# A change to a kernel

A Trainium2 kernel in raw Bass. Each change is traced through the code before it is run; then its result is given, and at the end why.

## The inputs

From the reference program:

~~~python
kernel_name = 'mk_flamingo_gated_d1_seqx_r8_35eb1a'
~~~

The reference program's inputs, by name, type and shape:

~~~text
x: float32 [32, 128, 128]
ctx_1024: float32 [32, 128, 128]
g_xattn: float32 [1]
g_ffn: float32 [1]
L0_ffn_in_proj_w: float32 [384, 128]
L0_ffn_in_proj_b: float32 [384]
L0_ffn_out_proj_w: float32 [128, 128]
L0_ffn_out_proj_b: float32 [128]
L0_ffn_gate_w: float32 [8, 128]
L0_ffn_gate_b: float32 [8]
L0_ffn_expert_w: float32 [8, 128, 128]
L0_ffn_expert_b: float32 [8, 128]
L0_ffn_ln1_w: float32 [128]
L0_ffn_ln1_b: float32 [128]
L0_ffn_ln2_w: float32 [128]
L0_ffn_ln2_b: float32 [128]
~~~

## The kernel

This version passes the check below. Parts that the changes do not touch are left out, as marked.

~~~python
from contextlib import ExitStack
import numpy as np
import concourse.bass as bass
from concourse import mybir
ALU = mybir.AluOpType
ACT = mybir.ActivationFunctionType
AX_X = mybir.AxisListType.X
F32 = mybir.dt.float32
BF16 = mybir.dt.bfloat16
P = 128
B = 32
H = 16
D = P // H
HS = H // 2
NE = 8
HALF = NE // 2
G = 2
W = G * P
GROUPS = B // G
TILES = G * 4
HEADS = 4
# ... lines 22 to 26 left out
STACK = SLOTS + 1
LAG = 13
AV_LAG = LAG + 2
# ... lines 30 to 38 stand in the diff
DRAIN = LAST_TILE + 1
DRAINS = 8
WHOLE = PAIRED // 4 - 2
# ... lines 42 to 44 left out
SCALE = float(D) ** -0.5
EPS = 1e-5
MASKED = -1e30
def gated_block_kernel(nc, x, ctx_in, g_x, g_f, wq_t, wk_t, wv_t, wo_t, bq, bk, bv, bo,
# ... lines 49 to 51 left out
    with es:
        def sb(name, shape, dt=F32):
            return es.enter_context(nc.sbuf_tensor(name, shape, dt))
        def sem(name):
            return es.enter_context(nc.semaphore(name))
        idf = sb("idf", [P, P])
# ... lines 58 to 71 left out
        x_all = sb("x_all", [P, B, P]); c_all = sb("c_all", [P, B, P])
        xn2_all = sb("xn2_all", [P, B, P]); att_all = c_all
        qk = [sb(f"qk{i}", [P, HS, 2, W], BF16) for i in range(RING)]
        krow = sb("krow", [P, W], BF16)
        qrow = [sb(f"qrow{i}", [P, W], BF16) for i in range(2)]
        vaug = [sb(f"vaug{i}", [P, G, H, 48]) for i in range(RING)]
# ... lines 78 to 81 left out
        txr = sb("txr", [P, 2 * W])
        r32 = sb("r32", [P, 2 * W])
        part = [sb(f"part{i}", [P, 2 * PARTS, W], BF16) for i in range(2)]
        nm = [sb(f"nm{i}", [P, H]) for i in range(2)]
        mr = [sb(f"mr{i}", [P, H]) for i in range(2)]
        mst = [[sb(f"mst{y}{i}", [P, P], BF16) for i in range(2)] for y in range(2)]
# ... lines 88 to 94 stand in the diff
        st_bank = [ps(f"st_bank{i}", [P, 512]) for i in range(2)]
        u_bank = [ps(f"u_bank{i}", [P, 512]) for i in range(2)]
        t_bank = ps("t_bank", [P, 512])
        m_bank = ps("m_bank", [P, 512])
        m_bank_b = m_bank[:, :].bitcast(BF16)
        c_idf = sem("identity_loaded"); c_idb = sem("small_identity_loaded"); c_gates = sem("gates_loaded")
        c_tanh = sem("tanh_ready"); c_half = sem("exponent_set"); c_two = sem("expert_bias_zeroed")
        c_mst = sem("max_stacks_set"); c_low = [sem(f"lower_set{i}") for i in range(RING)]; c_val = [sem(f"value_columns_set{i}") for i in range(RING)]
        c_late = sem("later_constants_loaded"); c_l2 = sem("last_norm_gated"); c_w = sem("weights_permuted")
        c_zero = sem("rows_zeroed"); c_mz = sem("max_stacks_zeroed"); c_rows = sem("constant_rows_set"); c_krow = sem("constant_rows_stacked")
        x_in = [sem(f"x_loaded{i}") for i in range(AHEAD)]
        stat = sem("stats"); rstd_s = sem("rstd_steps"); ln = sem("ln_applied"); ln2 = sem("ln_second_applied"); perm = sem("context_permuted")
        rope = sem("rope_steps"); vx = sem("x_values"); vy = sem("y_values")
        tr = sem("transposed"); txr_s = sem("y_inputs_t_copied"); proj = sem("y_qk_projected")
        vproj = sem("y_v_projected"); h0_s = sem("high_parts"); r_s = sem("rests_of_high")
        h1_s = sem("middle_parts"); h2_s = sem("low_parts")
        stk = [sem(f"stacks_written{i}") for i in range(RING)]; sc = sem("scores"); mx = sem("maxima")
# ... lines 112 to 118 stand in the diff
        def in_y(u):
            return GROUPS <= u < UNITS
        def is_seq(q):
            return 0 <= q < SEQS
# ... lines 123 to 128 stand in the diff
        def one(t, q):
            return t[:, q % B, :]
        def stacked(u):
            return 16 * STACK * (u // RING + 1)
        def high_parts(u):
            return u + 1 if u < GROUPS else 2 * (u + 1) - GROUPS
        def rows_done(u):
            return (u + 1) * G if u < GROUPS else GROUPS * G + u - GROUPS + 1
        def row(sp, dst, src, semaphore):
            n = src.shape[0]
            sp.dma_start(dst, src.rearrange("(o n) -> o n", o=1).broadcast_to([dst.shape[0], n])
                         ).then_inc(semaphore, 16)
        def value_columns(engine, i):
            engine.memset(vaug[i][:, :, :, :], 0.0).then_inc(c_low[i], 1)
            engine.wait_ge(c_low[i], 1)
            engine.memset(vaug[i][:, :, :, 16 + D:17 + D], 1.0).then_inc(c_val[i], 1)
        def load_one(queue, u, dst, src):
            queue.dma_start(pair(dst, u), pair(src.rearrange("b s d -> s b d"), u)).then_inc(x_in[u % AHEAD], 16)
# ... lines 147 to 151 left out
        def later_constants(sp, first, end):
# ... lines 153 to 157 left out
            for i in range(first, end):
# ... lines 159 to 167 left out
                elif i == LATER - 1:
                    sp.dma_start(ebs[NE:G * NE, P:W], exp_b).then_inc(c_late, 16)
# ... lines 170 to 183 left out
            return qk[(q // G) % RING][SLOTS:P:8, :, 0, (q % G) * P:(q % G + 1) * P]
        def transposed_bank(m):
# ... lines 186 to 194 stand in the diff
                if 0 <= u < UNITS:
                    if u >= RING:
                        sp.wait_ge(st, (u - RING + 1) * TILES)
                    sp.dma_start(qk[u % RING][SLOTS:P:8, :, 0, :], qrow[in_y(u)][:, :]).then_inc(stk[u % RING], 16)
                    sp.wait_ge(h0_s, high_parts(u))
# ... lines 200 to 205 left out
                if AHEAD <= s + 7 < GROUPS:
# ... lines 207 to 212 left out
            sp.wait_ge(mts_s, SEQS)
            sp.wait_ge(mrow[q % 2], 16 * (q // 2))
            sp.dma_start(max_row(q), mts[q % 2][:, :]).then_inc(mrow[q % 2], 16)
        def pool_attention(pool, early):
            def deviation(u):
                pool.wait_ge(stat, (u + 1) * 4)
                if u >= 2:
                    pool.wait_ge(ln, rows_done(u - 2))
                by = 1.0 / SCALE ** 2 if in_x(u) else 1.0
                pool.tensor_scalar(ve[u % 2][:, :], mv[u % 2][:, :, 1], by, EPS * by,
                                   ALU.mult, ALU.add).then_inc(rstd_s, 1)
                pool.wait_ge(rstd_s, u * 2 + 1)
                pool.tensor_tensor(rstd[u % 2][:, :], ve[u % 2][:, :], mhalf[:, :], ALU.pow).then_inc(rstd_s, 1)
            def second_row(u):
                pool.wait_ge(rstd_s, u * 2 + 2)
                pool.tensor_scalar(one(xn2_all, u * G + 1), one(x_all, u * G + 1), mv[u % 2][:, 1, 0:1],
                                   rstd[u % 2][:, 1:2], ALU.subtract, ALU.mult).then_inc(ln2, 1)
# ... lines 230 to 235 left out
            def rotate(u, step):
# ... lines 237 to 255 left out
            def add_attention_bias(u):
                pool.wait_ge(tr, u + 1)
                pool.tensor_tensor(pair(xn2_all, u), pair(xn2_all, u), bob[:, :].unsqueeze(1).broadcast_to([P, G, P]),
                                   ALU.add).then_inc(biased, 1)
            def middle_part(u):
                pool.wait_ge(r_s, high_parts(u))
                pool.tensor_scalar(part[u % 2][:, 1:2 * PARTS:PARTS, :], r32[:, :].rearrange("c (o t) -> c o t", o=2), 1.0, 0.0,
                                   ALU.mult, ALU.add).then_inc(h1_s, 1)
            def low_part(u):
                pool.wait_ge(h1_s, u + 1)
                pool.tensor_tensor(part[u % 2][:, 2:2 * PARTS:PARTS, :], r32[:, :].rearrange("c (o t) -> c o t", o=2),
                                   part[u % 2][:, 1:2 * PARTS:PARTS, :], ALU.subtract).then_inc(h2_s, 1)
            def max_split(q):
                b = q % 2
                to = mst[q >= B][b][:, :].rearrange("q (half p hs) -> q half p hs", half=2, hs=HS)
# ... lines 271 to 275 left out
                pool.tensor_scalar(to[:, :, 0, :], whole, 1.0, 0.0, ALU.mult, ALU.add).then_inc(ms, 1)
                pool.wait_ge(ms, 4 * q + 1)
                pool.tensor_tensor(rest, whole, to[:, :, 0, :], ALU.subtract).then_inc(ms, 1)
                pool.wait_ge(ms, 4 * q + 2)
# ... lines 280 to 288 stand in the diff
                    pool.wait_ge(c_late, 16 * LATER)
# ... lines 290 to 321 stand in the diff
        def pe_attention(pe, early):
            def transpose_inputs(u):
                if in_x(u):
                    pe.wait_ge(ln, (u + 1) * G)
                    pe.wait_ge(perm, u + 1)
                    srcs = [xp[u % 2][:, 0, :], xp[u % 2][:, 1, :], cp[u % 2][:, 0, :], cp[u % 2][:, 1, :]]
# ... lines 328 to 337 stand in the diff
            def project(u):
                pe.wait_ge(txr_s, u - GROUPS + 1)
# ... lines 340 to 348 stand in the diff
                rows = slice(64 * half, 64 * half + 64)
                outs = slice(64 * block, 64 * block + 64)
                to = bank[outs, :].rearrange("p (j k) -> p j k", j=HEADS)[:, :, outs]
                pe.matmul(to, idb[rows, rows], mask[rows, rows].unsqueeze(1).broadcast_to([64, HEADS, 64]),
                          start=True, stop=False, skip_group_check=True)
            def product(bank, n, j, keys_first, quarters):
                u, t = divmod(n, TILES)
# ... lines 356 to 362 left out
                for outs in (slice(0, 64), slice(64, P)) if quarters else (slice(0, P),):
                    ins = pe.matmul(to[outs, :], fixed[:, outs], moving,
                                    start=not masked, stop=True, skip_group_check=masked)
                return ins
            def scores(n, m):
# ... lines 368 to 387 left out
                for j in range(HEADS):
                    if n is not None:
                        ins = product(s_bank[n % 2], n, j, False, quarters)
                        if j == HEADS - 1:
                            ins.then_inc(sc, 1)
                    if m is not None:
                        ins = product(st_bank[m % 2], m, j, True, quarters)
                        if j == HEADS - 1:
                            ins.then_inc(st, 1)
            def scores_of_two(m):
# ... lines 398 to 406 left out
                for j in range(HEADS):
                    for half in range(2):
                        ins = product(transposed_bank(m + half), m + half, j, True, True)
                        if j == HEADS - 1:
                            ins.then_inc(st, 1)
            def av(m):
                u, t = divmod(m, TILES)
                b, r, half = t // 4, (t % 4) // 2, t % 2
                pe.wait_ge(ex, m + 1)
                if t == 0:
                    if in_y(u):
                        pe.wait_ge(vy, u - GROUPS + 1)
# ... lines 419 to 425 stand in the diff
                    ins = pe.matmul(u_bank[b][32 * j:32 * j + 32, r * P:(r + 1) * P], v, pt[m % 4][:, j, :],
                                    start=half == 0, stop=half == 1, skip_group_check=True)
                ins.then_inc(av_s, 1)
            def transpose_max(q):
# ... lines 430 to 438 stand in the diff
                    ins = pe.transpose(u_bank[q % 2][:, W + r * P:W + (r + 1) * P], us[q % 2][:, r * P:(r + 1) * P],
                                       idf[:, :])
                ins.then_inc(ut, 1)
            for n in range(FIRST_SLOT, DRAIN):
                s, t = divmod(n, TILES)
                if n == 0:
                    pe.wait_ge(c_krow, 16 * RING)
                    pe.wait_ge(c_idb, 16)
# ... lines 447 to 482 stand in the diff
                if m - 2 < LAST_TILE:
                    av(m - 2)
                    av(m - 1)
        def act_attention(act, early):
            def high_part(u):
                if in_x(u):
                    act.wait_ge(tr, u + 1)
                else:
                    act.wait_ge(proj, u - GROUPS + 1)
                if u >= 2:
                    act.wait_ge(stk[(u - 2) % RING], stacked(u - 2))
                if in_x(u):
                    act.activation(part[u % 2][:, 0:2 * PARTS:PARTS, :],
                                   t_bank[:, :].rearrange("c (o t) -> c o t", o=2), ACT.Copy).then_inc(h0_s, 1)
                else:
                    for o, bias in enumerate((bqsc, bks)):
                        act.activation(part[u % 2][:, PARTS * o, :], t_bank[:, o * W:(o + 1) * W], ACT.Identity,
                                       bias=bias[:, :]).then_inc(h0_s, 1)
            def copy_inputs_t(u):
                act.wait_ge(tr, u + 1)
                if u > GROUPS:
                    act.wait_ge(vproj, u - GROUPS)
                act.activation(txr[:, :], t_bank[:, :], ACT.Copy).then_inc(txr_s, 1)
            def values(u):
                act.wait_ge(x_in[u % AHEAD], 32 * (u // AHEAD + 1))
                if u >= RING:
                    act.wait_ge(av_s, (u - RING + 1) * TILES)
                else:
                    act.wait_ge(c_val[u], 1)
                act.activation(vaug[u % RING][:, :, :, 16:16 + D],
                               pair(c_all, u).rearrange("k b (h d) -> k b h d", d=D), ACT.Copy).then_inc(vx, 1)
# ... lines 514 to 519 left out
            def copy_max(q):
# ... lines 521 to 523 left out
                act.activation(mts[q % 2][:, :], m_bank_b[:, 0:P], ACT.Copy).then_inc(mts_s, 1)
                act.wait_ge(mts_s, q + 1)
                act.dma_start(max_row(q), mts[q % 2][:, :]).then_inc(mrow[q % 2], 16)
            def copy_u(q):
                act.wait_ge(av_s, 4 * q + 4)
                if q >= 2:
                    act.wait_ge(ut, q - 1)
                act.activation(us[q % 2][:, :], u_bank[q % 2][:, 0:W], ACT.Copy).then_inc(ucopy, 1)
            for n in range(FIRST_SLOT, DRAIN):
                s, t = divmod(n, TILES)
                if s == LATE_STEP and t == TILES - 1:
                    act.wait_ge(c_late, 16 * LATER)
                    for dst, src, by in ((wqp, wq, SCALE), (wkp, wk, 1.0)):
                        act.activation(dst[:, :].rearrange("i (half d hs) -> i half d hs", half=2, hs=HS),
                                       src[:, :].rearrange("i (d hs half) -> i half d hs", half=2, hs=HS),
# ... lines 539 to 564 stand in the diff
                if m < LAST_TILE:
                    exp(m)
                    exp(m + 1)
                early(n)
        def dve_attention(dve, early):
            def statistics(u):
                if in_x(u):
                    dve.wait_ge(x_in[u % AHEAD], 32 * (u // AHEAD + 1))
                else:
                    dve.wait_ge(res, (u - GROUPS + 1) * G)
                if u >= 2:
                    dve.wait_ge(ln, rows_done(u - 2))
                if in_y(u - 2):
                    dve.wait_ge(ln2, u - 2 - GROUPS + 1)
                for b in range(G):
                    dve.bn_stats(stats[u % 2][:, b, :], one(x_all, u * G + b)).then_inc(stat, 1)
# ... lines 581 to 583 left out
            def normalised(u):
                dve.wait_ge(rstd_s, u * 2 + 2)
                if u >= 2:
                    dve.wait_ge(tr, u - 1)
                for b in range(G):
                    dve.tensor_scalar(xp[u % 2][:, b, :].rearrange("q (x hs) -> q x hs", hs=HS),
                                      one(x_all, u * G + b).rearrange("q (hs x) -> q x hs", hs=HS),
                                      mv[u % 2][:, b, 0:1], rstd[u % 2][:, b:b + 1],
                                      ALU.subtract, ALU.mult).then_inc(ln, 1)
            def first_row(u):
                dve.wait_ge(rstd_s, u * 2 + 2)
                dve.tensor_scalar(one(xn2_all, u * G), one(x_all, u * G), mv[u % 2][:, 0, 0:1],
                                  rstd[u % 2][:, 0:1], ALU.subtract, ALU.mult).then_inc(ln, 1)
            def rest_of_high(u):
                dve.wait_ge(h0_s, high_parts(u))
                if u >= 1:
                    dve.wait_ge(h2_s, u)
                if in_x(u):
                    dve.tensor_tensor(r32[:, :].rearrange("c (o t) -> c o t", o=2),
                                      t_bank[:, :].rearrange("c (o t) -> c o t", o=2),
                                      part[u % 2][:, 0:2 * PARTS:PARTS, :], ALU.subtract).then_inc(r_s, 1)
                else:
                    for o, bias in enumerate((bqsc, bks)):
                        dve.scalar_tensor_tensor(out=r32[:, o * W:(o + 1) * W], in0=t_bank[:, o * W:(o + 1) * W],
                                                 scalar=bias[:, 0:1], in1=part[u % 2][:, PARTS * o, :],
# ... lines 609 to 617 stand in the diff
                q, t = divmod(n, 4)
                r, half = t // 2, t % 2
                dve.wait_ge(sc, n + 1)
                if t == 0 and q >= 2:
                    dve.wait_ge(ms, 4 * (q - 2) + 4)
                first = HS * half + HEADS * r
# ... lines 624 to 645 stand in the diff
                dve.tensor_copy(mts[q % 2][:, :], m_bank_b[:, 0:P]).then_inc(mts_s, 1)
            def copy_u(q):
                dve.wait_ge(av_s, 4 * q + 4)
                dve.wait_ge(ut, q - 1)
                dve.tensor_copy(us[q % 2][:, :], u_bank[q % 2][:, 0:W]).then_inc(ucopy, 1)
            for n in range(FIRST_SLOT, DRAIN):
                s, t = divmod(n, TILES)
                if n == TILES:
                    dve.wait_ge(c_tanh, 1)
                if s == LATE_STEP + 2 and t == 0:
                    dve.wait_ge(c_late, 16 * LATER)
# ... lines 657 to 670 stand in the diff
                    value_columns(dve, 0)
                if n == FIRST_SLOT + TILES + 2:
# ... lines 673 to 687 stand in the diff
                if n == 4 * WHOLE + U_NORM:
                    normalise(WHOLE)
                if d == 0:
                    copy_max(SEQS - 1)
                early(n)
                if d % 2 == 0:
                    copy_u(WHOLE + 1 + d // 2)
                else:
                    normalise(WHOLE + 1 + d // 2)
        def rstd_of(pool, v_in, v_eps, r_out, semaphore, k):
            pool.tensor_scalar(v_eps, v_in, 1.0, EPS, ALU.mult, ALU.add).then_inc(semaphore, 1)
# ... lines 699 to 716 left out
        z_ot = sem("z_att_transposed"); z_otc = sem("z_att_t_copied")
# ... lines 718 to 724 left out
        H1 = 1 + 2 * G
# ... lines 726 to 734 left out
        def logit_columns(g):
            first = 0 if g else W
# ... lines 737 to 751 left out
        def z_pe(pe):
            def transpose_att(g, gc):
                i = gc % 2
                pe.wait_ge(norm, B + (g + 1) * G)
# ... lines 756 to 761 stand in the diff
                    ins = pe.transpose(t_bank[:, b * P:(b + 1) * P], one(att_all, g * G + b), idf[:, :])
                ins.then_inc(z_ot, 1)
            def project(g, gc):
# ... lines 765 to 771 stand in the diff
                    dst = m_bank[:, b * P:(b + 1) * P]
                    ins = pe.matmul(dst, zo_t[i][:, b * P:(b + 1) * P], wo[:, :], start=True, stop=True)
                ins.then_inc(z_proj, 1)
            def transpose_n(g, gc):
# ... lines 776 to 781 stand in the diff
                for b in range(G):
                    ins = pe.transpose(t_bank[:, b * P:(b + 1) * P], zn[i][:, b, :], idf[:, :])
                ins.then_inc(z_nt, 1)
            def logits(g, gc):
                i = gc % 2
                pe.wait_ge(z_x1c, g + 1)
                if gc == 1:
                    pe.wait_ge(norm, SEQS - 1)
                if gc >= 1:
                    pe.wait_ge(z_gate, (g - 1) * GATE + 1)
                    pe.wait_ge(z_gtc, g)
                for b in range(G):
                    ins = pe.matmul(logit_columns(g)[:, b * NE:(b + 1) * NE], zx1t[i][:, b * P:(b + 1) * P], gwt[:, :],
                                    start=True, stop=True)
                ins.then_inc(z_lg, 1)
            def experts(g, gc, k):
# ... lines 798 to 805 left out
                for b in range(G):
                    ins = pe.matmul(e_bank[b][k][:, :], zx1t[i][:, b * P:(b + 1) * P],
# ... lines 808 to 815 left out
            def gated_sum(g, gc):
# ... lines 817 to 825 left out
                for e in range(HALF // 2):
                    ins = pe.matmul(dst.rearrange("q (b d) -> q b d", b=G), idf[:, :], zyp[:, :, e, :],
# ... lines 828 to 838 left out
            def body(s, c):
# ... lines 840 to 851 left out
                if in_z(c, 0):
                    project(s, c)
                if in_z(c, 1):
# ... lines 855 to 872 stand in the diff
                if n == DRAIN + 7:
                    experts(0, 0, 1)
                    transpose_att(2, 2)
                    gates_t(0, 0)
            def steps():
                project(2, 2)
                logits(1, 1)
# ... lines 880 to 882 left out
        def z_act(act):
            def copy_att(g, gc):
# ... lines 885 to 888 left out
                act.activation(zo_t[i][:, :], t_bank[:, 0:W], ACT.Copy).then_inc(z_otc, 1)
            def copy_x1(g, gc):
                i = gc % 2
                act.wait_ge(z_nt, g + 1)
                if gc >= 2:
                    act.wait_ge(z_y[1], g - 1)
                act.activation(zx1t[i][:, :], t_bank[:, 0:W], ACT.Identity, bias=l1bc[:, :],
                               scale=l1wc[:, :]).then_inc(z_x1c, 1)
# ... lines 897 to 903 left out
            def gates_exp(g, gc):
                act.wait_ge(z_gate, g * GATE + 2)
                for b in range(G):
                    ins = act.activation(zp[:, b, :], zl[:, b, :], ACT.Exp, bias=zm[:, b:b + 1])
                ins.then_inc(z_exp, 1)
# ... lines 909 to 914 left out
            def gate_experts(g, gc):
# ... lines 916 to 920 left out
                for b in range(G):
                    for e in range(HALF):
                        ins = act.activation(zyg[:, b, e, :], e_bank[b][1][:, e * P:(e + 1) * P], ACT.Copy,
                                             scale=zg[i][:, b, HALF + e:HALF + e + 1])
                ins.then_inc(z_yg, 1)
            def gate_last_experts(g, gc):
# ... lines 927 to 930 left out
                for e in range(HALF):
                    for b in range(G):
                        ins = act.activation(zyg[:, b, e, :], e_bank[b][1][:, e * P:(e + 1) * P], ACT.Copy,
                                             scale=zg[i][:, b, HALF + e:HALF + e + 1])
                    ins.then_inc(z_yg, 1)
            def body(s, c):
                if in_z(c, 2):
                    gates_exp(s - 2, c - 2)
# ... lines 939 to 946 left out
                if in_z(c, 1):
                    copy_x1(s - 1, c - 1)
# ... lines 949 to 963 stand in the diff
                    copy_gates(0, 0)
                    gate_experts(0, 0)
# ... lines 966 to 975 left out
        def z_dve(dve):
            def attention_sum(g, gc):
                i = gc % 2
                dve.wait_ge(z_proj, g + 1)
                dve.wait_ge(biased, g + 1)
                dve.tensor_tensor(zh[i][:, :, :], m_bank[:, 0:W].rearrange("q (b d) -> q b d", b=G),
                                  zpair(xn2_all, g), ALU.add).then_inc(z_h, 1)
                dve.wait_ge(z_h, g * H1 + 1)
                for b in range(G):
                    dve.bn_stats(zst[i][:, b, :], zh[i][:, b, :]).then_inc(z_h, 1)
                dve.wait_ge(z_h, g * H1 + 1 + G)
                for b in range(G):
                    dve.bn_aggr(zmv[i][:, b, :], zst[i][:, b, :]).then_inc(z_h, 1)
            def normalise1(g, gc):
                i = gc % 2
                dve.wait_ge(z_rs, (g + 1) * 2)
                if gc >= 2:
                    dve.wait_ge(z_nt, g - 1)
                    dve.wait_ge(z_x1, (g - 2) * 2 + 1)
                for b in range(G):
                    dve.tensor_scalar(zn[i][:, b, :], zh[i][:, b, :], zmv[i][:, b, 0:1], zrs[i][:, b:b + 1],
                                      ALU.subtract, ALU.mult).then_inc(z_n, 1)
# ... lines 998 to 1076 left out
            def body(s, c):
# ... lines 1078 to 1083 left out
                if in_z(c, 1):
                    normalise1(s - 1, c - 1)
                if in_z(c, 2):
                    experts(s - 2, c - 2)
                if in_z(c, 0):
                    attention_sum(s, c)
                if in_z(c, 3):
                    all_experts(s - 3, c - 3)
                    if s - 3 == LAST - 1:
                        weigh(LAST - 1)
                    if s - 3 == LAST:
                        close(LAST - 1)
# ... lines 1096 to 1111 stand in the diff
            def steps():
                attention_sum(2, 2)
                z_steps(body)
            return early, steps
        def z_pool(pool):
            def x1(g, gc):
                i = gc % 2
                pool.wait_ge(z_n, (g + 1) * G)
                pool.tensor_tensor(zw[:, :, :], zn[i][:, :, :], l1w[:, :].unsqueeze(1).broadcast_to([P, G, P]),
                                   ALU.mult).then_inc(z_x1, 1)
                pool.wait_ge(z_x1, g * 2 + 1)
                if gc >= 2:
                    pool.wait_ge(z_acc, (g - 2) * ACC + G)
                pool.tensor_tensor(zx1[i][:, :, :], zw[:, :, :], l1b[:, :].unsqueeze(1).broadcast_to([P, G, P]),
                                   ALU.add).then_inc(z_x1, 1)
# ... lines 1127 to 1138 left out
            def factor1(g, gc):
                i = gc % 2
                pool.wait_ge(z_h, (g + 1) * H1)
                if gc >= 2:
                    pool.wait_ge(z_n, (g - 1) * G)
                rstd_of(pool, zmv[i][:, :, 1], zve[i][:, :], zrs[i][:, :], z_rs, g * 2)
# ... lines 1145 to 1154 left out
            def body(s, c):
# ... lines 1156 to 1163 left out
                if in_z(c, 0):
                    factor1(s, c)
                if in_z(c, 3) and s - 3 < LAST:
                    factor2(s - 3, c - 3)
            def early(n):
                if n == DRAIN - 18:
                    for t in (l2w, l2b):
                        pool.tensor_scalar(t[:, :], t[:, :], tg[:, 1:2], 0.0, ALU.mult, ALU.add).then_inc(c_l2, 1)
                    pool.wait_ge(c_l2, 2)
                g = n - DRAIN + 17
# ... lines 1174 to 1186 stand in the diff
                z_steps(body)
            return early, steps
# ... lines 1189 to 1192 left out
        def _(sp):
            load_one(sp, 0, x_all, x)
            sp.dma_start(idf[:, :], ident).then_inc(c_idf, 16)
            load_one(sp, 1, x_all, x)
# ... lines 1197 to 1286 left out
~~~

## The check

Each version is built for the chip and then run in the instruction-level simulator with its race detector on. The run must end, and the outputs must be finite and agree with the reference within bounds. A version can fail by a data race, a semaphore race, a deadlock, NaN or inf, wrong values, a read of memory that it has not written, or a refusal by the build. The simulator fills memory that was never written with NaN and refuses most reads of bytes that still belong to an earlier tile.

## Change 1, to the kernel above

~~~diff
--- before.py
+++ after.py
@@ -30,9 +30,12 @@
 U_COPY = AV_LAG + 4
 U_TURN = U_COPY + 1
 U_NORM = U_COPY + 2
-U_ADD = U_COPY + 3
+PAIR_TURN = TILES + AV_LAG + 2
+PAIR_NORM = PAIR_TURN + 1
+PAIR_ADD = PAIR_TURN + 2
 UNITS = 2 * GROUPS
 SEQS = UNITS * G
+APART = SEQS - 6
 LAST_TILE = UNITS * TILES
 FIRST_SLOT = -3 * TILES
 PAIRED = LAST_TILE + 1 - LAG
@@ -88,7 +91,7 @@
         mts = [sb(f"mts{i}", [P, P], BF16) for i in range(2)]
         pt = [sb(f"pt{i}", [P, HEADS, P]) for i in range(4)]
         us = [sb(f"us{i}", [P, W]) for i in range(2)]
-        rec = [sb(f"rec{i}", [P, H]) for i in range(2)]; ao = [sb(f"ao{i}", [P, P]) for i in range(2)]
+        rec = [sb(f"rec{i}", [P, H]) for i in range(2)]; ao = [sb(f"ao{i}", [P, G, P]) for i in range(2)]; recs = sb("recs", [P, G * H])
         def ps(name, shape, dt=F32):
             return es.enter_context(nc.psum_tensor(name, shape, dt))
         s_bank = [ps(f"s_bank{i}", [P, 512]) for i in range(2)]
@@ -112,7 +115,7 @@
         ms = sem("max_split_steps"); mt = sem("max_transposed"); mts_s = sem("max_t_copied")
         mrow = [sem(f"max_rows_written{b}") for b in range(2)]
         st = sem("scores_t"); ex = sem("exponentials"); av_s = sem("av")
-        ucopy = sem("u_copied"); ut = sem("u_transposed"); rec_s = sem("reciprocal"); norm = sem("normalised")
+        ucopy = sem("u_copied"); ut = sem("u_transposed"); rec_s = sem("reciprocal"); recs_s = sem("pair_reciprocals"); norm = sem("normalised")
         res = sem("x_residual_added"); biased = sem("attention_bias_added")
         def in_x(u):
             return 0 <= u < GROUPS
@@ -123,6 +126,9 @@
         def seq_at(n, delay):
             q, r = divmod(n - delay, 4)
             return q if r == 0 and is_seq(q) else None
+        def turned_unit(n, delay):
+            v, r = divmod(n - delay, TILES)
+            return v if r == 0 and 0 <= v < APART // G else None
         def pair(t, u):
             g = u % GROUPS
             return t[:, g * G:(g + 1) * G, :]
@@ -186,9 +192,9 @@
             if m < PAIRED:
                 return st_bank[m % 2]
             return (s_bank, st_bank)[(m - PAIRED) // 2 % 2][m % 2]
-        def seq_between(n, delay):
+        def seq_between(n, delay, first):
             q = seq_at(n, delay)
-            return q if q is not None and q <= WHOLE else None
+            return q if q is not None and first <= q <= WHOLE else None
         def sp_attention(sp):
             for s in range(FIRST_SLOT // TILES, UNITS):
                 u = s + 2
@@ -280,9 +286,9 @@
                 pool.tensor_scalar(to[:, :, 1, :], rest, 1.0, 0.0, ALU.mult, ALU.add).then_inc(ms, 1)
                 pool.wait_ge(ms, 4 * q + 3)
                 pool.tensor_tensor(to[:, :, 2, :], rest, to[:, :, 1, :], ALU.subtract).then_inc(ms, 1)
-            def add_residual(q):
-                pool.wait_ge(norm, q + 1)
-                pool.tensor_tensor(one(x_all, q), one(x_all, q), ao[q % 2][:, :], ALU.add).then_inc(res, 1)
+            def add_residual(v):
+                pool.wait_ge(norm, (v + 1) * G)
+                pool.tensor_tensor(pair(x_all, v), pair(x_all, v), ao[v % 2][:, :, :], ALU.add).then_inc(res, G)
             for n in range(FIRST_SLOT, DRAIN):
                 s, t = divmod(n, TILES)
                 if s == LATE_STEP + 1 and t == 0:
@@ -290,32 +296,33 @@
                 q = seq_at(n, 4)
                 if q is not None:
                     max_split(q)
-                q = seq_at(n, U_ADD)
-                if q is not None and q < B:
-                    add_residual(q)
-                if in_y(s + 3):
+                v = turned_unit(n, PAIR_ADD)
+                if v is not None and in_x(v):
+                    add_residual(v)
+                if 0 <= s + 1 < UNITS:
+                    if t == 0:
+                        middle_part(s + 1)
                     if t == 1:
-                        second_row(s + 3)
-                        rotate(s + 3, 0)
-                    if t == 2:
-                        rotate(s + 3, 1)
-                        rotate(s + 3, 2)
-                if 0 <= s + 2 < UNITS:
-                    if t == (4 if in_x(s + 2) else 5):
-                        middle_part(s + 2)
-                    if t == (5 if in_x(s + 2) else 6):
-                        low_part(s + 2)
-                if in_y(s + 2) and t == 3:
-                    add_attention_bias(s + 2)
-                if in_y(s + 3) and t == 5:
-                    rotate(s + 3, 3)
-                if in_y(s + 4) and t == 7:
-                    deviation(s + 4)
+                        low_part(s + 1)
                 if in_x(s + 3):
                     if t == 5:
                         deviation(s + 3)
                     if t == 6:
                         permute_context(s + 3)
+                if in_y(s + 4) and t == 5:
+                    deviation(s + 4)
+                if in_y(s + 3):
+                    if t == 2:
+                        second_row(s + 3)
+                    if t == 3:
+                        rotate(s + 3, 0)
+                    if t == 5:
+                        rotate(s + 3, 1)
+                        rotate(s + 3, 2)
+                    if t == 6:
+                        rotate(s + 3, 3)
+                if in_y(s + 2) and t == 7:
+                    add_attention_bias(s + 2)
                 early(n)
             for n in range(DRAIN, DRAIN + DRAINS):
                 early(n)
@@ -328,10 +335,10 @@
                 else:
                     pe.wait_ge(rope, (u - GROUPS + 1) * 4)
                     srcs = [xr[:, 0, :], xr[:, 1, :], one(xn2_all, u * G), one(xn2_all, u * G + 1)]
-                if u > GROUPS:
-                    pe.wait_ge(vy, u - GROUPS)
-                elif u >= 1:
+                if u >= 1:
                     pe.wait_ge(r_s, high_parts(u - 1))
+                if u >= 5:
+                    pe.wait_ge(norm, (u - 4) * G)
                 for i, a in enumerate(srcs):
                     ins = pe.transpose(t_bank[:, i * P:(i + 1) * P], a, idf[:, :])
                 ins.then_inc(tr, 1)
@@ -340,9 +347,9 @@
                 pe.matmul(t_bank[:, 0:W], wqp[:, :], txr[:, 0:W], start=True, stop=True)
                 pe.matmul(t_bank[:, W:2 * W], wkp[:, :], txr[:, 0:W], start=True, stop=True).then_inc(proj, 1)
             def project_v(u):
-                pe.wait_ge(r_s, high_parts(u))
-                for b in range(G):
-                    ins = pe.matmul(t_bank[:, b * P:(b + 1) * P], txr[:, (G + b) * P:(G + b + 1) * P], wv[:, :],
+                pe.wait_ge(mts_s, (u - 2) * G)
+                for b in range(G):
+                    ins = pe.matmul(m_bank[:, W + b * P:W + (b + 1) * P], txr[:, (G + b) * P:(G + b + 1) * P], wv[:, :],
                                     start=True, stop=True)
                 ins.then_inc(vproj, 1)
             def triangle(bank, mask, block, half):
@@ -419,7 +426,11 @@
                     else:
                         pe.wait_ge(vx, u + 1)
                 if t % 4 == 0 and m >= TILES:
-                    pe.wait_ge(norm, m // 4 - 1)
+                    q = m // 4 - G
+                    if q < APART:
+                        pe.wait_ge(ucopy, q + 1)
+                    else:
+                        pe.wait_ge(norm, q + 1)
                 for j in range(HEADS):
                     h = 2 * (HEADS * r + j) + half
                     v = vaug[u % RING][:, b, h, 16 * (1 - half):16 * (1 - half) + 32]
@@ -430,9 +441,20 @@
                 pe.wait_ge(ms, 4 * q + 4)
                 if q >= 1:
                     pe.wait_ge(mts_s, q)
-                if q >= SEQS - 2:
-                    pe.wait_ge(z_h, (q - SEQS + 2) * H1 + 1)
+                if SEQS - 3 <= q < SEQS - 1:
+                    pe.wait_ge(z_h, (q - SEQS + 3) * H1 + 1)
+                if q % G == 1 and in_y((q + 3) // G):
+                    pe.wait_ge(vy, (q + 3) // G - GROUPS + 1)
                 pe.transpose(m_bank_b[:, 0:P], mst[q >= B][q % 2][:, :], idb[:, :]).then_inc(mt, 1)
+            def transpose_pair(v):
+                pe.wait_ge(ucopy, (v + 1) * G)
+                pe.wait_ge(r_s, high_parts(min(v + 4, UNITS - 1)))
+                if v == APART // G - 1:
+                    pe.wait_ge(z_otc, 2)
+                for b in range(G):
+                    for r in range(2):
+                        ins = pe.transpose(t_bank[:, b * W + r * P:b * W + (r + 1) * P], us[b][:, r * P:(r + 1) * P], idf[:, :])
+                    ins.then_inc(ut, 1)
             def transpose_u(q):
                 pe.wait_ge(ucopy, q + 1)
                 for r in range(2):
@@ -447,36 +469,35 @@
                 if s == LATE_STEP + 2 and t == 0:
                     pe.wait_ge(c_late, 16 * LATER)
                     pe.wait_ge(c_w, 3)
-                q = seq_at(n, 6)
-                if q is not None:
-                    transpose_max(q)
                 tile_n = n if 0 <= n < LAST_TILE else None
                 tile_m = n - LAG if 0 <= n - LAG < LAST_TILE else None
                 if tile_n is not None or tile_m is not None:
                     scores(tile_n, tile_m)
                 if 0 <= n - AV_LAG < LAST_TILE:
                     av(n - AV_LAG)
-                q = seq_between(n, U_TURN)
+                v = turned_unit(n, PAIR_TURN)
+                if v is not None:
+                    transpose_pair(v)
+                q = seq_between(n, U_TURN, APART)
                 if q is not None:
                     transpose_u(q)
-                if in_x(s + 2) and t == 1:
+                if (in_x(s + 2) and t == 5) or (in_y(s + 2) and t == 4):
                     transpose_inputs(s + 2)
-                if in_y(s + 2):
-                    if t == 0:
-                        transpose_inputs(s + 2)
-                    if t == 2:
-                        project(s + 2)
-                    if t == 5:
-                        project_v(s + 2)
+                if in_y(s + 2) and t == 5:
+                    project(s + 2)
+                    project_v(s + 2)
+                q = seq_at(n, 5)
+                if q is not None:
+                    transpose_max(q)
                 early(n)
             for d in range(DRAINS):
                 n, m = DRAIN + d, PAIRED + 2 * d
                 if m < LAST_TILE:
                     scores_of_two(m)
+                if n == 4 * WHOLE + U_TURN:
+                    transpose_u(WHOLE)
                 if d == 0:
                     transpose_max(SEQS - 1)
-                if n == 4 * WHOLE + U_TURN:
-                    transpose_u(WHOLE)
                 early(n)
                 if d % 2 == 1:
                     transpose_u(WHOLE + 1 + d // 2)
@@ -539,26 +560,25 @@
                                        ACT.Copy, scale=by).then_inc(c_w, 1)
                     act.activation(bqsc[:, :], bqs[:, :], ACT.Copy, scale=SCALE).then_inc(c_w, 1)
                     act.wait_ge(c_w, 3)
+                if in_x(s + 2) and t == 6:
+                    high_part(s + 2)
+                if in_y(s + 2) and t == 5:
+                    copy_inputs_t(s + 2)
                 q = seq_at(n, 6)
                 if q is not None:
                     copy_max(q)
                 if 0 <= n - LAG < LAST_TILE:
                     exp(n - LAG)
-                q = seq_between(n, U_COPY)
+                q = seq_between(n, U_COPY, 0)
                 if q is not None:
                     copy_u(q)
                 if in_x(s) and t == 4:
                     values(s)
-                if in_x(s + 2) and t == 2:
-                    high_part(s + 2)
-                if s + 2 == 0 and t == 4:
+                if s + 1 == 0 and t == 1:
                     act.wait_ge(h1_s, 1)
                     stack_parts(act, 0, 1)
-                if in_y(s + 2):
-                    if t == 1:
-                        copy_inputs_t(s + 2)
-                    if t == 3:
-                        high_part(s + 2)
+                if in_y(s + 2) and t == 6:
+                    high_part(s + 2)
                 early(n)
             for n in range(DRAIN, DRAIN + DRAINS):
                 m = PAIRED + 2 * (n - DRAIN)
@@ -609,9 +629,10 @@
                                                  op0=ALU.add, op1=ALU.subtract).then_inc(r_s, 1)
             def values(u):
                 dve.wait_ge(vproj, u - GROUPS + 1)
+                dve.wait_ge(mts_s, (u - 2) * G + 1)
                 dve.wait_ge(av_s, (u - RING + 1) * TILES)
                 dve.tensor_tensor(vaug[u % RING][:, :, :, 16:16 + D],
-                                  t_bank[:, 0:W].rearrange("k (b h d) -> k b h d", b=G, d=D),
+                                  m_bank[:, W:2 * W].rearrange("k (b h d) -> k b h d", b=G, d=D),
                                   bvb[:, :].rearrange("k (h d) -> k h d", d=D).unsqueeze(1)
                                   .broadcast_to([P, G, H, D]), ALU.add).then_inc(vy, 1)
             def maxima(n):
@@ -624,22 +645,32 @@
                 dve.tensor_reduce(nm[q % 2][:, first:first + HEADS],
                                   s_bank[n % 2][:, :].rearrange("q (j k) -> q j k", j=HEADS),
                                   AX_X, ALU.max, negate=True).then_inc(mx, 1)
+            def normalise_pair(v):
+                view = t_bank[:, :].rearrange("q (h w) -> q h w", w=16)
+                dve.wait_ge(ut, (v + 1) * G)
+                if v >= 1:
+                    dve.wait_ge(norm, v * G)
+                dve.reciprocal(recs[:, :], view[:, :, D]).then_inc(recs_s, 1)
+                dve.wait_ge(recs_s, v + 1)
+                rb = recs[:, :].unsqueeze(2).broadcast_to([P, G * H, D])
+                if in_y(v):
+                    dve.tensor_tensor(pair(att_all, v).rearrange("q b (h d) -> q (b h) d", d=D),
+                                      view[:, :, 0:D], rb, ALU.mult).then_inc(norm, G)
+                else:
+                    if v >= 2:
+                        dve.wait_ge(res, (v - 1) * G)
+                    dve.scalar_tensor_tensor(out=ao[v % 2][:, :, :].rearrange("q b (h d) -> q (b h) d", d=D),
+                                             in0=view[:, :, 0:D], scalar=tg[:, 0:1], in1=rb,
+                                             op0=ALU.mult, op1=ALU.mult).then_inc(norm, G)
             def normalise(q):
                 b = q % 2
                 view = u_bank[b][:, W:2 * W].rearrange("q (h w) -> q h w", w=16)
                 dve.wait_ge(ut, q + 1)
                 dve.reciprocal(rec[b][:, :], view[:, :, D]).then_inc(rec_s, 1)
-                dve.wait_ge(rec_s, q + 1)
+                dve.wait_ge(rec_s, q - APART + 1)
                 rb = rec[b][:, :].unsqueeze(2).broadcast_to([P, H, D])
-                if q >= B:
-                    dve.tensor_tensor(one(att_all, q).rearrange("q (h d) -> q h d", d=D),
-                                      view[:, :, 0:D], rb, ALU.mult).then_inc(norm, 1)
-                else:
-                    if q >= 2:
-                        dve.wait_ge(res, q - 1)
-                    dve.scalar_tensor_tensor(out=ao[b][:, :].rearrange("q (h d) -> q h d", d=D),
-                                             in0=view[:, :, 0:D], scalar=tg[:, 0:1], in1=rb,
-                                             op0=ALU.mult, op1=ALU.mult).then_inc(norm, 1)
+                dve.tensor_tensor(one(att_all, q).rearrange("q (h d) -> q h d", d=D),
+                                  view[:, :, 0:D], rb, ALU.mult).then_inc(norm, 1)
             def copy_max(q):
                 dve.wait_ge(mt, q + 1)
                 dve.wait_ge(mrow[q % 2], 16 * (q // 2))
@@ -657,14 +688,16 @@
                     dve.wait_ge(c_w, 3)
                 if 0 <= n < LAST_TILE:
                     maxima(n)
-                q = seq_between(n, U_NORM)
+                q = seq_between(n, U_NORM, APART)
                 if q is not None:
                     normalise(q)
-                if in_x(s + 2):
-                    if t == 0:
-                        normalised(s + 2)
-                    if t == 3:
-                        rest_of_high(s + 2)
+                v = turned_unit(n, PAIR_NORM)
+                if v is not None:
+                    normalise_pair(v)
+                if in_x(s + 2) and t == 0:
+                    normalised(s + 2)
+                if 0 <= s + 2 < UNITS and t == 7:
+                    rest_of_high(s + 2)
                 if in_x(s + 3) and t == 4:
                     statistics(s + 3)
                 if n == FIRST_SLOT + 5:
@@ -673,15 +706,12 @@
                     value_columns(dve, 1)
                 if n == FIRST_SLOT + 2 * TILES + 2:
                     value_columns(dve, 2)
-                if in_y(s + 4) and t == 5:
+                if in_y(s + 4) and t == 4:
                     statistics(s + 4)
+                if in_y(s + 1) and t == 0:
+                    values(s + 1)
                 if in_y(s + 3) and t == 1:
                     first_row(s + 3)
-                if in_y(s + 2):
-                    if t == 4:
-                        rest_of_high(s + 2)
-                    if t == 7:
-                        values(s + 2)
                 early(n)
             for d in range(DRAINS):
                 n = DRAIN + d
@@ -756,6 +786,7 @@
                 if gc == 0:
                     pe.wait_ge(vy, GROUPS)
                     pe.wait_ge(r_s, high_parts(UNITS - 1))
+                    pe.wait_ge(norm, APART - G)
                 if gc >= 2:
                     pe.wait_ge(z_x1c, g - 1)
                 for b in range(G):
@@ -765,7 +796,7 @@
                 i = gc % 2
                 pe.wait_ge(z_otc, g + 1)
                 if gc <= 2:
-                    pe.wait_ge(mts_s, min(SEQS - 2 + gc, SEQS))
+                    pe.wait_ge(mts_s, SEQS - 3 + gc if gc < 2 else SEQS)
                 if gc >= 1:
                     pe.wait_ge(z_h, (g - 1) * H1 + 1)
                 for b in range(G):
@@ -776,6 +807,8 @@
                 i = gc % 2
                 pe.wait_ge(z_n, (g + 1) * G)
                 pe.wait_ge(z_otc, min(g + 2, GROUPS) if g != 1 else 2)
+                if gc == 0:
+                    pe.wait_ge(norm, APART)
                 if gc == 1:
                     pe.wait_ge(z_x1c, 1)
                     pe.wait_ge(z_gate, 1)
@@ -855,18 +888,18 @@
                     logits(s - 1, c - 1)
                     experts(s - 1, c - 1, 0)
             def early(n):
+                if n == DRAIN - 14:
+                    transpose_att(0, 0)
+                if n == DRAIN - 12:
+                    transpose_att(1, 1)
                 if n == DRAIN - 10:
-                    transpose_att(0, 0)
+                    project(0, 0)
                 if n == DRAIN - 6:
-                    project(0, 0)
-                if n == DRAIN - 5:
-                    transpose_att(1, 1)
+                    project(1, 1)
+                    transpose_n(0, 0)
+                if n == DRAIN - 4:
+                    logits(0, 0)
                 if n == DRAIN - 2:
-                    transpose_n(0, 0)
-                    project(1, 1)
-                if n == DRAIN:
-                    logits(0, 0)
-                if n == DRAIN + 2:
                     transpose_n(1, 1)
                 if n == DRAIN + 6:
                     experts(0, 0, 0)
@@ -949,15 +982,15 @@
                 if in_z(c, 2) and s - 2 < LAST:
                     gate_experts(s - 2, c - 2)
             def early(n):
-                if n == DRAIN - 9:
+                if n == DRAIN - 13:
                     copy_att(0, 0)
-                if n == DRAIN - 4:
+                if n == DRAIN - 11:
                     copy_att(1, 1)
+                if n == DRAIN - 5:
+                    copy_x1(0, 0)
+                if n == DRAIN - 2:
+                    gates_exp(0, 0)
                 if n == DRAIN - 1:
-                    copy_x1(0, 0)
-                if n == DRAIN + 2:
-                    gates_exp(0, 0)
-                if n == DRAIN + 3:
                     copy_x1(1, 1)
                 if n == DRAIN + 7:
                     copy_att(2, 2)
@@ -1096,16 +1129,16 @@
                         weigh(LAST)
                         close(LAST)
             def early(n):
+                if n == DRAIN - 9:
+                    attention_sum(0, 0)
+                if n == DRAIN - 7:
+                    normalise1(0, 0)
                 if n == DRAIN - 5:
-                    attention_sum(0, 0)
+                    attention_sum(1, 1)
                 if n == DRAIN - 3:
-                    normalise1(0, 0)
-                if n == DRAIN - 1:
-                    attention_sum(1, 1)
-                if n == DRAIN + 1:
                     shift_logits(0, 0)
                     normalise1(1, 1)
-                if n == DRAIN + 4:
+                if n == DRAIN:
                     gating(0, 0)
                 if n == DRAIN + 6:
                     experts(0, 0)
@@ -1174,13 +1207,13 @@
                 if 0 <= g < GROUPS:
                     pool.tensor_tensor(zpair(x_all, g), zpair(x_all, g), l2b[:, :].unsqueeze(1).broadcast_to([P, G, P]),
                                        ALU.add).then_inc(z_xb, 1)
+                if n == DRAIN - 8:
+                    factor1(0, 0)
+                if n == DRAIN - 6:
+                    x1(0, 0)
                 if n == DRAIN - 4:
-                    factor1(0, 0)
+                    factor1(1, 1)
                 if n == DRAIN - 2:
-                    x1(0, 0)
-                if n == DRAIN:
-                    factor1(1, 1)
-                if n == DRAIN + 2:
                     x1(1, 1)
             def steps():
                 factor1(2, 2)
~~~

### Trace

1. Hunks in order:
- Constants: PAIR_TURN=25, PAIR_NORM=26, PAIR_ADD=27, APART=58.
- Buffers: `ao` becomes [P,G,P], `recs` is new. Semaphore `recs_s` is new.
- Helpers: `turned_unit` (v<29), and `seq_between` takes a first sequence.
- Pool: residual by pair (`res` +G); middle, low, rotate, second-row, deviation and bias calls move slots.
- PE: `transpose_inputs` waits change; `project_v` moves to `m_bank[:, W:]`; `av` waits `ucopy` or `norm`; `transpose_max` waits `z_h` and `vy`; new `transpose_pair` into `t_bank`; slots move.
- ACT: `high_part` and `copy_inputs_t` move.
- DVE: `values` reads `m_bank`, new `normalise_pair`, `rec_s` rebased, slots move.
- Tail stage: new `norm`, `mts_s` waits; early calls of PE, ACT, DVE and Pool move earlier.

2. Numbers: TILES=8, GROUPS=16, UNITS=32, SEQS=64, LAST_TILE=256, DRAIN=257, PAIRED=244, WHOLE=59. Pair v turns at n=8v+25, normalises at 8v+26, adds at 8v+27. The last, v=28, is at 249 and 250. `norm` grows by 2 per pair to 58, then by 1 from q=58 (n=253) on. `rec_s` counts only from q=58, and its wait `q - APART + 1` starts at 1, so it agrees.

3. Is `t_bank` shared safely inside the attention loop? `transpose_pair(v)` in slot s=v+3, t=1 waits `r_s` for unit v+4, read by DVE at slot v+2, t=7. `transpose_inputs(u)` waits `norm, (u - 4) * G`; with u=v+5 that is 2(v+1), exactly pair v normalised. For y units, `project` waits `txr_s` and `high_part` waits `proj`. All three users take turns through waits.

4. Does `project_v` collide in `m_bank`? It waits `mts_s` 2s only, while maximum 2s-1 is the latest transposed before slot s, t=5: `transpose_max(q)` runs at n=4q+5, so q=2s-1 is at t=1 and q=2s at t=5 after `project_v`. 2s counts cover q up to 2s-1, so the copy is done. Then `values(s+1)` at t=0 waits `mts_s, (u-2)*G+1`, which covers q=2s-2, and `transpose_max(2s-1)` at t=1 waits `vy` for unit (q+3)//2=s+1. DVE reaches `values` at n=8s after maxima(8s), whose scores PE issues before n=8s+1. RING is left out, but at a ring of four the `av_s` wait needs tile 8s-17, issued at n=8s-2. No cycle appears in that case.

5. Do the pair accumulators get overwritten? `ao[v % 2]` waits `res, (v-1)*G`, pair v-2 added. `recs` waits `norm, v*G`. `us[b]` is recopied at 8v+27 by `copy_u(2v+2)` after `ut` reaches 2v+1, and pair v's first half is that count. `av` into `u_bank` waits `ucopy` for q<58; nothing else in that bank is read then, because the pair lands in `t_bank`. `normalise_pair` has one PSUM input in each operation; `recs` is SBUF. These close.

6. Tail, `m_bank`: `project(0,0)` at n=247 waits `mts_s` 61 (q=60 copied at 246). `transpose_max(61)` at 249 waits `z_h` 1 (attention_sum(0), DVE 248). `project(1,1)` at 251 waits `mts_s` 62. `transpose_max(62)` at 253 waits `z_h` H1+1 (DVE 252). The chain is complete.

7. Tail, `t_bank`. The early calls now read: PE `transpose_att(0, 0)` at DRAIN-14=243, `transpose_att(1, 1)` at DRAIN-12=245, `project(0, 0)` at DRAIN-10=247. ACT: `copy_att(0, 0)` at 244, `copy_att(1, 1)` at 246. Both transposes write `t_bank[:, b * P:(b + 1) * P]`, columns 0 to 255, and `copy_att` reads `t_bank[:, 0:W]`, the same bytes. Question: what holds the transpose of g=1 until the copy of g=0 has read them?
The function waits `norm, B + (g+1)*G` (36), then under `gc == 0` waits `vy`, `r_s` and `norm, APART - G`, and under `gc >= 2` waits `z_x1c`. For gc=1 only the `norm` wait of 36 runs, long satisfied. There is no `z_otc` wait in it.
In the earlier order `project(0, 0)` at DRAIN-6 came before `transpose_att(1, 1)` at DRAIN-5, and its `pe.wait_ge(z_otc, g + 1)` supplied that order. Now it comes two slots after.

8. Could another wait on PE between 243 and 245 cover it? ACT issues exp(231) in slot 244 and then `copy_att(0, 0)`. To order the copy, PE would need an ACT event later than it, which means exp(232) or later. At n=245 PE makes scores(245, 232), so no wait ahead of them can be for exp(232), and av(230) waits `ex` 231, the exp of slot 243. `transpose_max(60)` at 245 waits `ms` and `mts_s` 60, whose copy is ACT slot 242 (q=59). `transpose_pair` runs at 241 and 249 only, and its `z_otc` 2 wait comes after the damage. The `ms` chain goes through Pool and DVE maxima, which need `sc` from PE; the DVE and Pool early calls start their dependence on `z_otc` only through `z_proj`, at 248. The scores waits are partly left out, but by the exp count above none on exp can reach past the copy.
So PE's write of g=1 and ACT's read of g=0 are unordered. The Trainium skill's PSUM page says a TensorE write against a ScalarE read in one bank and quadrant raises a collision, and engines run independently without semaphores.

9. The rest of the tail: `transpose_pair(28)` waits `z_otc` 2; `transpose_n(0,0)` at 251 waits `norm` 58 (DVE 250); `transpose_n(1,1)` at 255 waits `z_x1c` 1 and `z_gate` 1, supplied by ACT 252 and DVE 254. None loops back.

10. Compute increments of G=2 on `norm` and `res` are a lesser doubt: the Trainium skill's overview lists compute semaphores as incrementing by 1, with no stated refusal of 2. Weighing: step 8 leaves a pair of accesses to `t_bank` with no order on any schedule, which a race detector reports whatever the timing. Values might also change if ACT is late, but the race is met first. The forecast is a data race between `transpose_att(1, 1)` and `copy_att(0, 0)`.

Verdict before the run: it fails with a data race (chance of passing: 8 in 100).

### Result

The version failed with a data race.

~~~text
PsumBankConflict: PSUM bank conflict (core 0): PE WRITE(t_bank) and the earlier Activation READ(t_bank) both use PSUM bank 6, partitions 0-31, and nothing orders them: the earlier instruction is Activation instruction #501 and engine PE is only synchronized with Activation instructions through #498.
Prior Instruction I-10311 : ACT Activation wait:S[z_att_transposed]>=1 out=[dt.float32@z_att_t0_set:[[256, 128], [1, 256]]] in=[dt.float32@t_bank_set:[[512, 128], [1, 256]], 0, 1, 0] func=ActivationFunctionType.Copy  update:S[z_att_t_copied]++1
Current Instruction I-7896 :  PE Matmult wait:S[normalised]>=36 out=[dt.float32@t_bank_set:[[512, 128], [1, 128]]] in=[dt.float32@idf_set:[[128, 128], [1, 128]], dt.float32@c_all_set+256:[[4096, 128], [1, 128]]] start_tensor_calc=True stop_tensor_calc=True is_transpose=True tile_size=(128, 128) tile_position=(0, 0) 
~~~

## Trying a fix

Step 8 found this. Activation #501, the copy_att(0, 0) read of t_bank, is unordered with the PE transpose carrying normalised >= 36, which is transpose_att(1, 1); PE knows Activation only through #498. The repair needs a z_otc wait of 1 before that write, for gc == 1 only, keeping the early slots.

~~~diff
--- before.py
+++ after.py
@@ -788,4 +788,6 @@
                     pe.wait_ge(r_s, high_parts(UNITS - 1))
                     pe.wait_ge(norm, APART - G)
+                if gc == 1:
+                    pe.wait_ge(z_otc, g)
                 if gc >= 2:
                     pe.wait_ge(z_x1c, g - 1)
~~~

PE at 245 now waits for the copy issued by ACT at 244, which besides earlier `av` and transpose calls of PE needs only scores and the transpose that PE has issued by then, so no cycle appears. The later t_bank users wait on z_otc 2, norm 58, z_x1c 1 and z_gate 1, and the m_bank handovers alternate through mts_s and z_h. The risk is a second fault in the tail after slot 245, where several helpers and buffer declarations are left out; it looks modest. Chance of passing: 83 in 100.

The patched version passed the check.

The patched version passed, so the one wait closes the reported pair and no second fault showed; it was not run on a chip. It cures the fault and gives up the overlap of the g=1 transpose with `copy_att(0, 0)`. Issuing `project(0, 0)` before `transpose_att(1, 1)` would also order them (not run), but at the cost of part of the re-timing. The forecast's "needs only scores and the transpose" rests on lines 885 to 888 of `copy_att` and on the body of `exp`, which are left out; of the waits of `copy_att` the message shows only `z_att_transposed` at 1.

## Why change 1 failed

The rule that decides is this: two engines may not use one PSUM bank and quadrant with nothing ordering them. Before the change, `project(0, 0)` stood at DRAIN-6, ahead of the transpose at DRAIN-5, and its `pe.wait_ge(z_otc, g + 1)` ordered the two.

A chip can be harmed (not run): a late copy would read g=1 in place of g=0, and colliding accesses can return wrong read data.

The trace in hindsight. The right cause was reached. Step 7 decided it, by finding no `z_otc` wait for gc=1, and step 8 excluded a cover from elsewhere, as the message bears out. Recounted, and they hold: 36, 243 to 247, exp(231) in slot 244, exp(230) in slot 243, pairs at 241 and 249.

Step 4 reasoned for "a ring of four", since RING is left out. Step 8 leaned on the scores waits, which are not printed, and step 9 on unseen code that raises `z_gate`. The patched version keeps the `m_bank` sharing, the pair buffers and the increments by G that step 10 doubted, so the check accepts all of these.

To carry over. When early calls are re-timed on an engine's queue, list the waits each moved call used to inherit from a call issued before it. Here a transpose into a shared PSUM bank lost the `z_otc` wait that `project` had made for it.
